# A change to a kernel

A Trainium2 kernel in raw Bass. Each change is traced through the code before it is run; then its result is given, and at the end why.

## The inputs

From the reference program:

~~~python
kernel_name = 'mk_prb_d1_jaxref_r8_9cd6d6'
~~~

The reference program's inputs, by name, type and shape:

~~~text
L0_attn_x: float32 [32, 256, 128]
L0_attn_W_x: float32 [256, 128]
L0_attn_b_x: float32 [256]
L0_attn_W_g: float32 [256, 128]
L0_attn_b_g: float32 [256]
L0_attn_conv_w: float32 [256, 1, 3]
L0_attn_conv_b: float32 [256]
L0_attn_A_raw: float32 [256, 16]
L0_attn_B_ssm: float32 [256, 16]
L0_attn_C_ssm: float32 [256, 16]
L0_attn_W_dt: float32 [256, 128]
L0_attn_b_dt: float32 [256]
L0_attn_W_out: float32 [128, 256]
L0_attn_b_out: float32 [128]
L0_attn_ln_g: float32 [128]
L0_attn_ln_b: float32 [128]
L0_ffn_W1: float32 [8, 128, 512]
L0_ffn_b1: float32 [8, 512]
L0_ffn_W2: float32 [8, 512, 128]
L0_ffn_b2: float32 [8, 128]
~~~

## The kernel

This version passes the check below. Parts that the changes do not touch are left out, as marked.

~~~python
from contextlib import ExitStack
import concourse.bass as bass
from concourse import mybir
ALU = mybir.AluOpType
ACT = mybir.ActivationFunctionType
AX_X = mybir.AxisListType.X
F32 = mybir.dt.float32
F32R = mybir.dt.float32r
BF16 = mybir.dt.bfloat16
I32 = mybir.dt.int32
U32 = mybir.dt.uint32
P = 128
Q = 32
NQ = P // Q
FT = 256
EPS = 1e-5
SOFT = 20.0
DT_MIN, DT_MAX = 0.001, 2.0
def ssm_moe_layer(nc, x, W_x, b_x, W_g, b_g, conv_w, conv_b, A_raw, B_ssm, C_ssm, W_dt, b_dt,
                  W_out, b_out, ln_g, ln_b, W1, b1, W2, b2, out):
    B, L, D = x.shape
    H, S = A_raw.shape
    E, _, DFF = W1.shape
    assert D == P and H % P == 0 and DFF % P == 0 and L % P == 0
    NTOK = B * L
    NT = NTOK // P
    HB = H // P
    KB = DFF // P
    NC = L // Q
    BC = B * NC
    CH = 512
    NCH = NTOK // CH
    TPC = CH // P
    NG = P // NQ
    NPAIR = HB * NG // 2
    PPB = NG // 2
    MAXT = (NTOK + E * (FT - 1)) // FT
    ROWS = (MAXT + 2) * FT
    QT = 4
    TQ = NT // QT
    NACT = 11
    GB = 4
    NGATE = B // GB
    FH = FT // P
    NPM = 6
    AVF = 3
    NYP = 8
    with ExitStack() as ctx:
        def sb(name, shape, dt=F32):
            return ctx.enter_context(nc.sbuf_tensor(name, shape, dt))
        def sem(name):
            return ctx.enter_context(nc.semaphore(name))
        xs_dram = nc.dram_tensor("sorted_tokens", [ROWS, D], F32).ap()
        ys_dram = nc.dram_tensor("sorted_outputs", [ROWS, D], F32).ap()
        RA = sb("RA", [P, NTOK])
        RB = sb("RB", [P, HB, NTOK])
        RC = sb("RC", [P, HB, NTOK])
        XN = RA[:, :].rearrange("p (t d) -> p t d", d=D)
        UT = [RA[:, :].rearrange("p (g c) -> p g c", g=NG), RC[:, 0, :].rearrange("p (g c) -> p g c", g=NG)]
        YT = [RC[:, 1, :], RA[:, :]]
        INTRA = RB[:, 0, :].rearrange("p (g m) -> p g m", m=P)
        NGRP = HB * NG
        INJ = RB[:, 1, 0:NGRP * NQ * S].rearrange("p (g m) -> p g m", m=NQ * S)
        READ = RB[:, 1, NGRP * NQ * S:NGRP * NQ * S + NPAIR * P].rearrange("p (r m) -> p r m", m=P)
        RR = sb("RR", [P, 7 * CH], F32R)
        xh = [RR[:, s * CH:(s + 1) * CH] for s in range(2)]
        xl = [RR[:, (2 + s) * CH:(3 + s) * CH] for s in range(2)]
        PW = RR[:, 4 * CH:4 * CH + 2 * 3 * HB * P].rearrange("p (v j m) -> p v j m", v=2, m=P)
        W1h = [RR[:, o * DFF:(o + 1) * DFF] for o in (0, 1, 4)]
        W1l = [RR[:, o * DFF:(o + 1) * DFF] for o in (2, 3, 5)]
        XT = RR[:, 6 * DFF:6 * DFF + 2 * FT]
        XTF = sb("XTF", [P, FT])
        AR = sb("AR", [P, 11 * CH])
        xin = [AR[:, s * CH:(s + 1) * CH].rearrange("p (t d) -> p t d", d=D) for s in range(2)]
        mb = [AR[:, (2 + s) * CH:(3 + s) * CH] for s in range(2)]
        eb = [AR[:, (4 + s) * CH:(5 + s) * CH] for s in range(2)]
        junk = AR[:, 6 * CH:7 * CH]
        W2S = [AR[:, s * DFF:(s + 1) * DFF].rearrange("p (k d) -> p k d", k=KB) for s in range(3)]
        W1RAW = [AR[:, 3 * CH:4 * CH], AR[:, 9 * CH:10 * CH], AR[:, 10 * CH:11 * CH]]
        def raw_slot(k):
            return k + 1 if k < 2 else 0 if k == 2 else k % 3
        def raw_loads(k):
            return sum(raw_slot(j) == raw_slot(k) for j in range(k + 1))
        HID = [AR[:, (4 + 2 * n) * CH:(6 + 2 * n) * CH].rearrange("p (k t) -> p k t", k=KB) for n in range(2)]
        XSIN = AR[:, 8 * CH:8 * CH + FT].rearrange("p (h d) -> p h d", h=FH)
        YSB = AR[:, 8 * CH + FT:9 * CH].rearrange("p (h d) -> p h d", h=FH)
        TG = AR[:, 9 * CH:11 * CH]
        identity = sb("identity", [P, P])
        vrows = sb("vrows", [8 + E * KB, P])
        VC = sb("VC", [P, 8 + E * KB])
        bx, bg, bdt, cb = (VC[:, 2 * n:2 * n + 2] for n in range(4))
        B1C = VC[:, 8:8 + E * KB].rearrange("p (e k) -> p e k", e=E)
        cw = sb("cw", [P, HB, 3])
# ... lines 94 to 127 left out
        FST = [sb(f"FST{k}", [P, 8, 6]) for k in range(2)]
        fs = [[sb(f"fs{n}_{k}", [P, 8]) for n in range(5)] for k in range(3)]
        o = [0]
        def carve(region, n, dt=F32):
            a = region[:, o[0]:o[0] + n]
            o[0] += n
            return a if dt == F32 else a.bitcast(dt)
        RC1 = RC[:, 1, :]
        ZERO = carve(RC1, 10 * D)
        ST = carve(RC1, NT * 6).rearrange("p (t k) -> p t k", k=6)
        lt = [carve(RC1, NT) for _ in range(12)]
        ti = carve(RC1, NT, I32)
        OH = carve(RC1, E * NT // 2, BF16)
        PI = carve(RC1, E * NT)
        PA = carve(RC1, E * NT)
        ONE = carve(RC1, E * NT)
        ULT = carve(RC1, P // 2, BF16)
        ONEB = carve(RC1, P // 2, BF16)
# ... lines 146 to 149 left out
        WRAW = carve(RC1, (3 * HB + HB) * D).rearrange("p (j d) -> p j d", d=D)
        NS2 = HB * S * (Q + 1)
        o[0] = 0
        EX = carve(RC1, NS2).rearrange("p (b s j) -> p b s j", b=HB, s=S)
        ER = carve(RC1, HB * S * Q).rearrange("p (b s j) -> p b s j", b=HB, s=S)
        KP = carve(RC1, HB * (2 * Q - 1)).rearrange("p (b j) -> p b j", b=HB)
        TA = carve(RC1, HB * (Q + 1) * Q)
        TB = carve(RC1, HB * (Q + 1) * Q)
        D0 = [AR[:, n * BC:(n + 1) * BC] for n in range(2)]
        SX = [AR[:, (2 + n) * BC:(3 + n) * BC] for n in range(2)]
        TB8 = 8
        NB8 = NT // TB8
        TC = TB8 * D
        def batch(region, k):
            return region[:, k * TC:(k + 1) * TC].rearrange("p (t d) -> p t d", d=D)
        NAR = NB8 // 2
        GA = [batch(AR[:, 2 * CH:], n) for n in range(NAR)] + [batch(RB[:, 0, 0:NTOK // 2], n) for n in range(NB8 - NAR)]
        TH = NTOK // 4
        VV = [batch(RB[:, 1, o4:], k) for o4 in (0, 2 * TH, TH, 3 * TH) for k in range(2)]
        assert NB8 == 8 and NG * P == NTOK // 2 and NG * NQ * S == NTOK // 4 and PPB * P == NTOK // 4
        PS = ctx.enter_context(nc.psum_tensor("PS", [P, 8, 512], F32))
        ps = [PS[:, n, :] for n in range(8)]
        lng_b = lng[:, :].rearrange("p (o d) -> p o d", o=1).broadcast_to([P, TB8, D])
        def vpsum(n, t):
            return ps[(2 * n + t // 4) % 8][:, (t % 4) * D:(t % 4 + 1) * D]
        s_x = [sem(f"x_loaded_{q}") for q in range(QT)]
        s_small = sem("small_loaded")
        s_wraw = sem("weights_loaded")
        s_const = sem("pool_constants")
        s_dve = sem("vector_chain")
        s_act = sem("scalar_chain")
        s_lnv = sem("variance_ready")
        s_lny = sem("rstd_estimate_ready")
        s_nmr = sem("scales_ready")
        s_nrm = sem("xn_quarter_ready_vector")
        s_nra = sem("xn_quarter_ready_scalar")
        s_wsh = sem("w1_high_ready")
        s_step = sem("pool_steps")
        s_step2 = sem("vector_steps")
        s_fg = sem("last_scaled")
        s_fp = sem("last_part_normalised_vector")
        s_actl = sem("last_log_ready")
        s_wt = sem("weights_transposed")
        s_wh = sem("weights_high_ready")
        s_wl = sem("weights_low_ready")
        s_vt = sem("vectors_transposed")
        s_vc = sem("vectors_ready")
        s_zero = sem("zero_tile_ready")
        s_fill = sem("sorted_tokens_cleared")
        s_oh = sem("one_hot_ready")
# ... lines 200 to 206 left out
        s_lo = [sem(f"chunk_low_ready_{s}") for s in range(2)]
        s_pr = [[sem(f"projected_{n}_{hb}") for hb in range(HB)] for n in ("dt", "u", "g")]
        s_min = [sem(f"clamped_ready_{hb}") for hb in range(HB)]
        s_dte = [sem(f"dt_bank_read_{hb}") for hb in range(HB)]
        s_ue = [sem(f"u_stored_{hb}") for hb in range(HB)]
        s_ge = [sem(f"z_stored_{hb}") for hb in range(HB)]
        s_exp = [sem(f"exp_ready_{hb}") for hb in range(HB)]
        s_ln = [sem(f"softplus_summed_{hb}") for hb in range(HB)]
        s_sig = sem("gate_piece_ready")
        s_asp = sem("a_softplus_input")
        s_asq = sem("a_softplus_done")
        s_earg = sem("exponents_ready")
        s_eexp = sem("decays_ready")
        s_jv = sem("iotas_ready")
        s_mat = sem("matrices_ready")
        s_w1 = [sem(f"w1_loaded_{s}") for s in range(3)]
        s_w2 = [sem(f"w2_loaded_{s}") for s in range(3)]
        s_ws = sem("w1_split")
        s_b2 = sem("b2_pair_ready")
        s_xs = sem("sorted_tile_loaded")
        s_tt = sem("sorted_tile_transposed")
        s_xtr = sem("sorted_tile_in_place")
        s_xlo = sem("sorted_tile_low_ready")
        s_m1 = [sem(f"expert_{n}_hidden") for n in "ab"]
        s_re = [sem(f"expert_{n}_relu") for n in "ab"]
        s_m2 = sem("expert_output_summed")
        s_ysb = sem("expert_output_in_sbuf")
        s_yad = sem("expert_bias_added")
# ... lines 235 to 258 left out
        ZR = 10
        XSR = ROWS // P
        NZ = -(-XSR // ZR)
        YR = (ROWS - NTOK) // P
# ... lines 263 to 273 left out
        NSMALL = len(small)
        def gate_cols(n):
            return slice(n * GB * L, (n + 1) * GB * L)
        def expert_bounds(eng):
            eng.wait_ge(s_bnd, 1)
            return [0] + [eng.value_load(tsi[0:1, e:e + 1], min_val=e, max_val=MAXT) for e in range(1, E + 1)]
        block = ctx.enter_context(nc.Block())
        @block.sync
        def _(sp):
            sp.sem_inc(s_yst, 16)
            for q in range(QT):
                sp.dma_start(XN[:, q * TQ:(q + 1) * TQ, :], x_v[:, q * TQ:(q + 1) * TQ, :]).then_inc(s_x[q], 16)
            for dst, src in small:
                sp.dma_start(dst, src, allow_slow_non_contiguous=True).then_inc(s_small, 16)
            sp.wait_ge(s_zero, 1)
            for n in range(NZ):
# ... lines 290 to 294 left out
            for k in range(2):
                sp.dma_start(W1RAW[raw_slot(k)], W1[k]).then_inc(s_w1[raw_slot(k)], 16)
            sp.wait_ge(s_nrm, 1)
            sp.wait_ge(s_nra, 1)
# ... lines 299 to 302 left out
            with sp.Fori(1, NCH // 2) as i:
                for s in range(2):
                    sp.wait_ge(s_xt[s], i)
                    sp.dma_start(xin[s], XN[:, bass.ds((i * 2 + s) * TPC, TPC), :]).then_inc(s_xin[s], 16)
            def load_w1(k):
                sp.dma_start(W1RAW[raw_slot(k)], W1[k % E]).then_inc(s_w1[raw_slot(k)], 16)
            def load_w2(k):
                sp.dma_start(W2S[k % 3], W2[k % E].rearrange("(k p) d -> p k d", p=P)).then_inc(s_w2[k % 3], 16)
                sp.dma_start(b2s[:, k % 3, :], b2[k % E:k % E + 1, :].broadcast_to([P, D])).then_inc(s_w2[k % 3], 16)
            bounds = expert_bounds(sp)
            sp.wait_ge(s_scat, 16 * NT)
            sp.dma_start(XSIN, xs_v[0]).then_inc(s_xs, 16)
            for s in range(2):
                sp.wait_ge(s_xt[s], NCH // 2)
                load_w2(s)
            sp.wait_ge(s_tt, 1)
            sp.dma_start(XSIN, xs_v[1]).then_inc(s_xs, 16)
            for hb in range(HB):
                sp.wait_ge(s_exp[hb], NCH)
                sp.wait_ge(s_dte[hb], NCH)
            load_w1(2)
            load_w2(2)
            w1_before = {1: [3], 2: [4, 5], 3: [6], 4: [7], 5: [8]}
            for g in range(E):
                if 1 <= g < E - 1:
                    sp.wait_ge(s_m2, bounds[g])
                    load_w2(g + 2)
                for k in w1_before.get(g, []):
                    if k == 4:
                        sp.wait_ge(s_earg, 1)
                    if k == 3 or k >= 6:
                        sp.wait_ge(s_ws, k if k == 3 else k - 2)
                    load_w1(k)
                with sp.Fori(bounds[g], bounds[g + 1]) as i:
                    sp.wait_ge(s_tt, i + 2)
                    sp.dma_start(XSIN, xs_v[bass.ds(i + 2, 1)].rearrange("o p h d -> p (o h) d")).then_inc(s_xs, 16)
                    sp.wait_ge(s_yad, i + 1)
                    sp.dma_start(ys_v[bass.ds(i, 1)].rearrange("o p h d -> p (o h) d"), YSB).then_inc(s_yst, 16)
            for n in range(NB8):
                if n % (NB8 // 2) == 0:
                    sp.wait_ge(s_yps, PPB if n == 0 else NPAIR)
                sp.dma_start(VV[n], x_v[:, n * TB8:(n + 1) * TB8, :]).then_inc(s_xr[n], 16)
            for n in range(NB8):
                if n == NB8 - 1:
                    sp.wait_ge(s_flast, 1)
                else:
                    sp.wait_ge(s_fo, n + 1)
                sp.dma_start(out_v[:, n * TB8:(n + 1) * TB8, :], VV[n]).then_inc(s_out, 16)
            sp.wait_ge(s_out, 16 * NB8)
        @block.gpsimd
        def _(pool):
            nc.gpsimd.memset(ZERO, 0.0).then_inc(s_zero, 1)
            nc.gpsimd.iota(jv[:, :], [[1, Q + 1]], base=0, channel_multiplier=0,
                           allow_small_or_imprecise_dtypes=True).then_inc(s_jv, 1)
            nc.gpsimd.iota(jr[:, :], [[-1, Q]], base=Q - 1, channel_multiplier=0,
                           allow_small_or_imprecise_dtypes=True).then_inc(s_jv, 1)
            nc.gpsimd.memset(identity[:, :], 0.0).then_inc(s_const, 1)
            nc.gpsimd.memset(ULT, 1.0).then_inc(s_const, 1)
            nc.gpsimd.memset(cmask[:, :], 1.0).then_inc(s_const, 1)
            pool.wait_ge(s_const, 3)
            nc.gpsimd.affine_select(out=identity[:, :], in_=identity[:, :], compare_op=ALU.not_equal, fill=1.0, base=0,
                                    pattern=[[-1, P]], channel_multiplier=1).then_inc(s_const, 1)
            nc.gpsimd.affine_select(out=ULT, in_=ULT, compare_op=ALU.is_gt, fill=0.0, base=0,
                                    pattern=[[1, P]], channel_multiplier=-1).then_inc(s_const, 1)
            nc.gpsimd.affine_select(out=cmask[:, :].rearrange("p (b c) -> p b c", c=NC),
                                    in_=cmask[:, :].rearrange("p (b c) -> p b c", c=NC), compare_op=ALU.is_gt,
                                    fill=0.0, base=0, pattern=[[0, B], [1, NC]], channel_multiplier=0).then_inc(s_const, 1)
            for q in range(QT):
                pool.wait_ge(s_nmr, q + 1)
                for t in range(q * TQ, (q + 1) * TQ - NACT):
                    ins = nc.gpsimd.tensor_scalar(XN[:, t, :], XN[:, t, :], mean[:, t:t + 1], rstd[:, t:t + 1],
                                                  ALU.subtract, ALU.mult)
                ins.then_inc(s_nrm, 1)
            pool.wait_ge(s_nrm, QT)
            pool.wait_ge(s_nra, QT)
            pool.wait_ge(s_pos, 1)
            pool.wait_ge(s_fill, 16 * (NZ + 2))
            for t in range(NT):
                nc.gpsimd.indirect_dma_start(out=xs_dram, out_offset=bass.IndirectOffsetOnAxis(ap=posi[:, t:t + 1], axis=0),
                                             in_=XN[:, t, :], in_offset=None).then_inc(s_scat, 16)
            def low_part(i):
                pool.wait_ge(s_xtr, i + 1)
                nc.gpsimd.tensor_tensor(XT[:, FT:2 * FT], XTF[:, :], XT[:, 0:FT].bitcast(F32), ALU.subtract
                                        ).then_inc(s_xlo, 1)
            bounds = expert_bounds(pool)
            low_part(0)
            for g in range(E):
                pool.wait_ge(s_w2[g % 3], 32 * (g // 3 + 1))
                pool.wait_ge(s_w2[(g + 1) % 3], 32 * ((g + 1) // 3 + 1))
                if g >= 1:
                    pool.wait_ge(s_yad, bounds[g])
                nc.gpsimd.tensor_tensor(b2p[:, :], b2s[:, g % 3, :], b2s[:, (g + 1) % 3, :], ALU.add).then_inc(s_b2, 1)
                pool.wait_ge(s_b2, 3 * g + 1)
                nc.gpsimd.tensor_scalar(b2p[:, :], b2p[:, :], 0.5, 0.0, ALU.mult, ALU.add).then_inc(s_b2, 1)
                pool.wait_ge(s_b2, 3 * g + 2)
                pool.wait_ge(s_small, 16 * NSMALL)
                nc.gpsimd.tensor_tensor(b2p[:, :], b2p[:, :], lnb[:, :], ALU.add).then_inc(s_b2, 1)
                pool.wait_ge(s_b2, 3 * g + 3)
                with pool.Fori(bounds[g], bounds[g + 1]) as i:
                    low_part(i + 1)
                    pool.wait_ge(s_ysb, i + 2)
                    nc.gpsimd.tensor_tensor(YSB, YSB, b2p[:, :].rearrange("p (o d) -> p o d", o=1).broadcast_to([P, FH, D]),
                                            ALU.add).then_inc(s_yad, 1)
            def gather(n):
                for t in range(TB8):
                    nc.gpsimd.indirect_dma_start(out=GA[n][:, t, :], out_offset=None, in_=ys_dram,
                                                 in_offset=bass.IndirectOffsetOnAxis(
                                                     ap=posi[:, n * TB8 + t:n * TB8 + t + 1], axis=0)).then_inc(s_gat[n], 16)
            def base(n):
                pool.wait_ge(s_gat[n], 16 * TB8)
                pool.wait_ge(s_xr[n], 16)
                nc.gpsimd.tensor_tensor(GA[n], GA[n], VV[n], ALU.add).then_inc(s_base, 1)
            pool.wait_ge(s_yst, bounds[E] * 16 + 16)
            pool.wait_ge(s_m2, bounds[E])
            pool.wait_ge(s_xs, bounds[E] * 16 + 32)
            pool.sem_inc(s_step, 1)
            pool.wait_ge(s_mat, 1)
            for n in range(NAR):
                gather(n)
            pool.wait_ge(s_yps, PPB)
            for n in range(NAR, NB8):
                gather(n)
# ... lines 425 to 427 left out
            for n in range(NAR, NB8):
                base(n)
            pool.wait_ge(s_base, NB8)
            for n in range(NB8 - 1):
                if n < NPM:
                    pool.wait_ge(s_fn, n + 1)
                    if n >= AVF:
                        pool.wait_ge(s_fp, n - AVF + 1)
                    nc.gpsimd.tensor_tensor(VV[n], VV[n], lng_b, ALU.mult).then_inc(s_fg, 1)
                pool.wait_ge(s_fg, n + 1)
                nc.gpsimd.tensor_tensor(VV[n], VV[n], GA[n], ALU.add).then_inc(s_fo, 1)
        @block.scalar
        def _(act):
            act.sem_inc(s_ysb, 1)
            nc.scalar.preload_act_table_set("natural_log_exp_and_others")
            act.dma_start(WRAW[:, 0:HB, :], W_dt.rearrange("(b p) d -> p b d", p=P)).then_inc(s_wraw, 16)
# ... lines 444 to 446 left out
            def quarter(q):
                act.wait_ge(s_lnv, q + 1)
                c = slice(q * TQ, (q + 1) * TQ)
                nc.scalar.activation(lt[5][:, c], lt[4][:, c], ACT.Ln).then_inc(s_act, 1)
                act.wait_ge(s_act, q + 1)
                nc.scalar.activation(lt[6][:, c], lt[5][:, c], ACT.Exp, scale=-0.5).then_inc(s_lny, 1)
            def normalise(q):
                act.wait_ge(s_nmr, q + 1)
                for t in range((q + 1) * TQ - NACT, (q + 1) * TQ):
                    ins = nc.scalar.activation(XN[:, t, :], XN[:, t, :], ACT.Identity, scale=rstd[:, t:t + 1],
                                               bias=nmr[:, t:t + 1])
                ins.then_inc(s_nra, 1)
# ... lines 459 to 466 left out
            def high(s, i):
                act.wait_ge(s_xt[s], i + 1)
                if not isinstance(i, int) or i:
                    act.wait_ge(s_pr[2][HB - 1], i * 2 + (s - 1))
                nc.scalar.activation(xh[s], ps[s], ACT.Copy).then_inc(s_hi[s], 1)
            def gate_input(c, odd):
                if odd:
                    act.wait_ge(s_pr[1][HB - 1], c + 1)
                    nc.scalar.activation(RB[:, HB - 1, bass.ds(c * CH, CH)], ps[4 + HB - 1], ACT.Identity,
                                         bias=bx[:, HB - 1:HB]).then_inc(s_ue[HB - 1], 1)
                for hb in range(HB):
                    act.wait_ge(s_pr[2][hb], c + 1)
                    nc.scalar.activation(RC[:, hb, bass.ds(c * CH, CH)], ps[6 + hb], ACT.Identity,
                                         bias=bg[:, hb:hb + 1]).then_inc(s_ge[hb], 1)
            def softplus(c, blocks=range(HB)):
                for hb in blocks:
                    act.wait_ge(s_min[hb], c + 1)
                    nc.scalar.activation(eb[hb], mb[hb], ACT.Exp).then_inc(s_exp[hb], 1)
                    act.wait_ge(s_exp[hb], c + 1)
                    nc.scalar.activation(eb[hb], eb[hb], ACT.Ln, bias=1.0, accum_out=acc1[:, hb, bass.ds(c, 1)]
                                         ).then_inc(s_ln[hb], 1)
# ... lines 488 to 493 left out
            act.wait_ge(s_vc, 1)
            bounds = expert_bounds(act)
            act.wait_ge(s_pos, 1)
            act.wait_ge(s_fill, 16 * (NZ + 2))
            softplus(0)
            high(0, 1)
            gate_input(0, False)
            softplus(1)
            with act.Fori(1, NCH // 2 - 1) as i:
                for s in range(2):
                    high(1 - s, i + s)
                    gate_input(i * 2 + (s - 1), s == 0)
                    softplus(i * 2 + s)
            high(1, NCH // 2 - 1)
            gate_input(NCH - 3, True)
            softplus(NCH - 2)
            gate_input(NCH - 2, False)
            def high_weights(k):
                act.wait_ge(s_w1[raw_slot(k)], 16)
                nc.scalar.activation(W1h[k], W1RAW[raw_slot(k)], ACT.Copy).then_inc(s_wsh, 1)
            high_weights(0)
            softplus(NCH - 1, [0])
            act.wait_ge(s_tt, 1)
            nc.scalar.activation(XTF[:, :], ps[0][:, 0:FT], ACT.Copy)
            act.wait_ge(s_pr[2][HB - 1], NCH)
            nc.scalar.activation(XT[:, 0:FT], ps[0][:, 0:FT], ACT.Copy).then_inc(s_xtr, 1)
            high_weights(1)
            gate_input(NCH - 1, True)
            softplus(NCH - 1, [1])
            nc.scalar.preload_act_table_set("sigmoid_and_others")
            NPIECE = HB * NGATE
            RCF = RC[:, :, :].rearrange("p b t -> p (b t)")
            def gate_piece(n):
                z = RCF[:, bass.ds(n * (GB * L), GB * L)]
                nc.scalar.activation(z, z, ACT.Sigmoid, scale=-1.0).then_inc(s_sig, 1)
            def place_tile(i):
                act.wait_ge(s_tt, i + 1)
                act.wait_ge(s_xlo, i)
                nc.scalar.activation(XTF[:, :], ps[4][:, 0:FT], ACT.Copy)
                nc.scalar.activation(XT[:, 0:FT], ps[4][:, 0:FT], ACT.Copy).then_inc(s_xtr, 1)
            for hb in range(HB):
# ... lines 535 to 537 left out
            for g in range(E):
                if g == 2:
                    with act.If(bounds[2] < NPIECE):
                        with act.Fori(bounds[2], NPIECE) as n:
                            gate_piece(n)
                    nc.scalar.preload_act_table_set("natural_log_exp_and_others")
                    act.wait_ge(s_earg, 1)
                    nc.scalar.activation(EX, EX, ACT.Exp)
                    nc.scalar.activation(ER, ER, ACT.Exp).then_inc(s_eexp, 1)
                with act.Fori(bounds[g], bounds[g + 1]) as i:
                    for n in range(2):
                        e = (g + n) % E
# ... lines 550 to 555 left out
                    if g < 2:
                        with act.If(i < NPIECE):
                            gate_piece(nc.s_assert_within(i, 0, NPIECE - 1, skip_runtime_bounds_check_because="the If"))
                    act.wait_ge(s_m2, i + 1)
                    act.wait_ge(s_yst, i * 16 + 16)
                    for h in range(FH):
                        ins = nc.scalar.activation(YSB[:, h, :], ps[5 + h][:, 0:D], ACT.Copy, scale=0.5)
                    ins.then_inc(s_ysb, 1)
            def again(n):
                act.wait_ge(s_base, n + 1)
                for t in range(TB8):
                    ti_ = n * TB8 + t
                    ins = nc.scalar.activation(VV[n][:, t, :], VV[n][:, t, :], ACT.Identity, scale=rstd[:, ti_:ti_ + 1],
                                               bias=nmr[:, ti_:ti_ + 1])
                ins.then_inc(s_xa, 1)
            AHEAD = 4
# ... lines 572 to 580 left out
            def apply(n):
                f = fs[n % 3]
                act.wait_ge(s_fr, n + 1)
                for t in range(TB8 if n < AVF else TB8 // 2):
                    ins = nc.scalar.activation(VV[n][:, t, :], vpsum(n, t), ACT.Identity,
                                               scale=f[3][:, t:t + 1], bias=f[4][:, t:t + 1])
                ins.then_inc(s_fn, 1)
# ... lines 588 to 599 left out
        def _(dve):
            count = [0]
            def link(ins):
                count[0] += 1
                ins.then_inc(s_dve, 1)
                dve.wait_ge(s_dve, count[0])
            V = nc.vector
# ... lines 607 to 613 left out
            def refine(v, y, a, b_):
                link(V.tensor_tensor(a, y, y, ALU.mult))
                link(V.tensor_tensor(b_, a, v, ALU.mult))
                link(V.tensor_scalar(a, b_, -0.5, 1.5, ALU.mult, ALU.add))
                link(V.tensor_tensor(y, y, a, ALU.mult))
            def variance(st, m, v, t1, t2):
                V.tensor_tensor(m, st[:, :, 1], st[:, :, 4], ALU.add)
                V.tensor_tensor(t1, st[:, :, 1], st[:, :, 4], ALU.subtract)
                link(V.tensor_tensor(v, st[:, :, 2], st[:, :, 5], ALU.add))
                link(V.scalar_tensor_tensor(t2, t1, 0.25, t1, ALU.mult, ALU.mult))
                V.tensor_scalar(m, m, 0.5, None, ALU.mult)
                link(V.scalar_tensor_tensor(t1, v, 1.0 / D, t2, ALU.mult, ALU.add))
            xd = lt[9][:, 0:2 * TQ].rearrange("p (t k) -> p t k", k=2)
            def statistics(q):
                c = slice(q * TQ, (q + 1) * TQ)
                dve.wait_ge(s_x[q], 16)
                for t in range(q * TQ, (q + 1) * TQ):
                    ins = V.bn_stats(ST[:, t, :], XN[:, t, :])
                link(ins)
                variance(ST[:, c, :], mean[:, c], lt[3][:, c], lt[1][:, c], lt[2][:, c])
                V.tensor_scalar(lt[4][:, c], lt[1][:, c], EPS, None, ALU.add).then_inc(s_lnv, 1)
            def scales(q):
                c = slice(q * TQ, (q + 1) * TQ)
                dve.wait_ge(s_lny, q + 1)
                link(V.tensor_copy(rstd[:, c], lt[6][:, c]))
                refine(lt[4][:, c], rstd[:, c], lt[7][:, c], lt[8][:, c])
                link(V.tensor_tensor(xd, XN[:, c, 0:2], mean[:, c].rearrange("p (t o) -> p t o", o=1).broadcast_to([P, TQ, 2]),
                                     ALU.subtract))
                V.scalar_tensor_tensor(nmr[:, c], mean[:, c], -1.0, rstd[:, c], ALU.mult, ALU.mult).then_inc(s_nmr, 1)
                link(V.tensor_tensor(xd, xd, rstd[:, c].rearrange("p (t o) -> p t o", o=1).broadcast_to([P, TQ, 2]),
                                     ALU.mult))
                link(V.tensor_tensor(lt[0][:, c], xd[:, :, 0], xd[:, :, 1], ALU.add))
# ... lines 646 to 667 left out
            def low(s, i):
                dve.wait_ge(s_hi[s], i + 1)
                V.tensor_tensor(xl[s], ps[s], xh[s].bitcast(F32), ALU.subtract).then_inc(s_lo[s], 1)
            dve.wait_ge(s_wh, 3 * HB)
            for n in range(3 * HB):
# ... lines 673 to 708 left out
            def clamp(c, hb):
                dve.wait_ge(s_pr[0][hb], c + 1)
                if not isinstance(c, int) or c:
                    dve.wait_ge(s_exp[hb], c)
                V.tensor_scalar(mb[hb], ps[2 + hb], bdt[:, hb:hb + 1], SOFT, ALU.add, ALU.min).then_inc(s_min[hb], 1)
                dve.wait_ge(s_min[hb], c + 1)
                V.scalar_tensor_tensor(junk, ps[2 + hb], bdt[:, hb:hb + 1], mb[hb], ALU.add, ALU.subtract,
                                       accum_out=acc2[:, hb, bass.ds(c, 1)]).then_inc(s_dte[hb], 1)
            def split_low(k):
                dve.wait_ge(s_wsh, k + 1)
                V.tensor_tensor(W1l[k % 3], W1RAW[raw_slot(k)], W1h[k % 3].bitcast(F32), ALU.subtract).then_inc(s_ws, 1)
            def step(s, i, last=False):
                c = i * 2 + s
                clamp(c, 0)
                if not last:
                    low(1 - s, i + s)
                clamp(c, 1)
                if last:
                    split_low(0)
                for hb in range(HB - s):
                    dve.wait_ge(s_pr[1][hb], c + 1)
                    V.tensor_scalar(RB[:, hb, bass.ds(c * CH, CH)], ps[4 + hb], bx[:, hb:hb + 1], None, ALU.add
                                    ).then_inc(s_ue[hb], 1)
            step(0, 0)
# ... lines 733 to 736 left out
            step(0, NCH // 2 - 1)
            step(1, NCH // 2 - 1, last=True)
            split_low(1)
            bounds = expert_bounds(dve)
            for hb in range(HB):
                dve.wait_ge(s_dte[hb], NCH)
                dve.wait_ge(s_ln[hb], NCH)
                dve.wait_ge(s_ue[hb], NCH)
            V.tensor_reduce(dtv[:, :, 0], acc1[:, :, :], AX_X, ALU.add)
            link(V.tensor_reduce(dtv[:, :, 1], acc2[:, :, :], AX_X, ALU.add))
            link(V.tensor_tensor(dtv[:, :, 0], dtv[:, :, 0], dtv[:, :, 1], ALU.add))
            link(V.tensor_scalar(dtv[:, :, 0], dtv[:, :, 0], 1.0 / NTOK, DT_MIN, ALU.mult, ALU.max))
            link(V.tensor_scalar(dtv[:, :, 0], dtv[:, :, 0], DT_MAX, None, ALU.min))
            dve.wait_ge(s_asq, 2)
            link(V.tensor_tensor(Aneg[:, :, :], sv[:, :, :], sv2[:, :, :], ALU.add))
            link(V.tensor_scalar(Aneg[:, :, :], Aneg[:, :, :], -1.0, None, ALU.mult))
            for hb in range(HB):
                link(V.tensor_scalar(aval[:, hb, :], Aneg[:, hb, :], dtv[:, hb, 0:1], None, ALU.mult))
            def split_weights(k):
                dve.wait_ge(s_w1[raw_slot(k)], 16 * raw_loads(k))
                if k >= 3:
                    dve.wait_ge(s_m2, bounds[k - 2])
                dve.sem_inc(s_step2, 1)
                V.tensor_copy(W1h[k % 3], W1RAW[raw_slot(k)]).then_inc(s_wsh, 1)
                split_low(k)
            dve.wait_ge(s_ws, 2)
            for hb in range(HB):
                for n in range(NGATE):
                    c = gate_cols(n)
                    u, z = RB[:, hb, c], RC[:, hb, c]
                    u3 = u.rearrange("p (b l) -> p b l", l=L)
                    t3 = TG.rearrange("p (b l) -> p b l", l=L)
                    link(V.tensor_scalar(TG, u, cwn[:, hb, 1:2], cbn[:, hb:hb + 1], ALU.mult, ALU.add))
                    link(V.scalar_tensor_tensor(t3[:, :, 1:L], u3[:, :, 0:L - 1], cwn[:, hb, 0:1], t3[:, :, 1:L],
                                                ALU.mult, ALU.add))
# ... lines 772 to 774 left out
                    link(V.tensor_tensor(TG, TG, z, ALU.mult))
                    link(V.tensor_tensor(z, u, TG, ALU.subtract))
                    if hb == 0 and n == 0:
                        dve.wait_ge(s_scat, 16 * NT)
                        dve.wait_ge(s_xin[0], 16 * NCH // 2)
                        dve.wait_ge(s_xin[1], 16 * NCH // 2)
                    w = GB * NC
                    link(V.transpose(UT[hb][:, :, n * w:(n + 1) * w].rearrange("p g c -> p c g"),
                                     z.rearrange("p (c i) -> p c i", i=Q)))
                    if hb == 0 and n == 0:
                        split_weights(2)
            dve.wait_ge(s_jv, 2)
            av = aval[:, :, :].rearrange("p b (s o) -> p b s o", o=1)
            for hb in range(HB):
                V.tensor_tensor(EX[:, hb], av[:, hb].broadcast_to([P, S, Q + 1]),
                                jv[:, :].rearrange("p (o j) -> p o j", o=1).broadcast_to([P, S, Q + 1]), ALU.mult)
                ins = V.tensor_tensor(ER[:, hb], av[:, hb].broadcast_to([P, S, Q]),
                                      jr[:, :].rearrange("p (o j) -> p o j", o=1).broadcast_to([P, S, Q]), ALU.mult)
            ins.then_inc(s_earg, 1)
            V.memset(INTRA.rearrange("p g m -> p (g m)"), 0.0)
            V.memset(INJ.rearrange("p g m -> p (g m)"), 0.0)
            V.memset(KP.rearrange("p b j -> p (b j)"), 0.0)
            V.memset(READ.rearrange("p g m -> p (g m)"), 0.0)
            dve.wait_ge(s_const, 6)
            link(V.tensor_copy(bop[:, :], bo[:, :]))
            link(V.tensor_tensor(bor[:, :], bo[:, :], bop[:, :], ALU.subtract))
            V.tensor_copy(bop[Q:2 * Q, :], bor[Q:2 * Q, :])
            link(V.tensor_copy(bop[2 * Q:, :], bor[2 * Q:, :]))
            link(V.tensor_tensor(bor[2 * Q:, :], bor[2 * Q:, :], bop[2 * Q:, :], ALU.subtract))
            link(V.tensor_copy(bop[2 * Q:, :], bor[2 * Q:, :]))
            link(V.tensor_reduce(half4[:, :, :], identity[:, :].rearrange("p (q h s) -> p h q s", q=NQ, h=2), AX_X, ALU.add))
            link(V.tensor_reduce(half[:, :], half4[:, :, :], AX_X, ALU.add))
            for k in range(3, E + 1):
                split_weights(k)
            dve.wait_ge(s_eexp, 1)
            V.tensor_scalar(sv[:, :, :], EX[:, :, :, 1], -1.0, None, ALU.add)
            link(V.tensor_scalar(sv2[:, :, :], Aneg[:, :, :], 1e-6, None, ALU.add))
            link(V.reciprocal(sv2[:, :, :], sv2[:, :, :]))
            link(V.tensor_tensor(sv[:, :, :], sv[:, :, :], sv2[:, :, :], ALU.mult))
            link(V.tensor_tensor(sv[:, :, :], sv[:, :, :], Bssm[:, :, :], ALU.mult))
            link(V.tensor_tensor(sv2[:, :, :], sv[:, :, :], Cssm[:, :, :], ALU.mult))
            KT = TA[:, 0:HB * Q * S].rearrange("p (b j s) -> p b j s", b=HB, s=S)
            for hb in range(HB):
                ins = V.tensor_tensor(KT[:, hb], EX[:, hb, :, 0:Q].rearrange("p s j -> p j s"),
                                      sv2[:, hb, :].rearrange("p (o s) -> p o s", o=1).broadcast_to([P, Q, S]), ALU.mult)
            link(ins)
# ... lines 821 to 823 left out
            TO = TA[:, 0:HB * Q * Q].rearrange("p (b i j) -> p b i j", b=HB, j=Q)
            TT = TB[:, 0:HB * Q * Q].rearrange("p (b g i) -> p b g i", b=HB, i=Q)
# ... lines 826 to 835 left out
            IE = TA[:, 0:HB * S * Q].rearrange("p (b s j) -> p b s j", b=HB, s=S)
            IT = TB[:, 0:HB * S * Q].rearrange("p (b g s) -> p b g s", b=HB, s=S)
# ... lines 838 to 848 left out
            RD = TA.rearrange("p (b i x) -> p b i x", b=HB, x=Q)
# ... lines 850 to 860 left out
            RT = TB.rearrange("p (r a i) -> p a r i", a=2, i=Q + 1)
# ... lines 862 to 869 left out
            link(V.tensor_tensor(A32[:, :], AP2[:, 0, :], AP2[:, 1, :], ALU.add))
            dve.wait_ge(s_re[0], bounds[E] * KB)
            for n in range(2):
                ins = V.memset(ps[n][:, 0:BC].rearrange("p (b c) -> p b c", c=NC)[:, :, 0], 0.0)
            ins.then_inc(s_mat, 1)
            def y_piece(hb, n):
                if n == 0:
                    dve.wait_ge(s_yev, (hb + 1) * PPB)
                w = BC // NYP
                V.transpose(YT[hb][:, n * w * Q:(n + 1) * w * Q].rearrange("p (c i) -> p c i", i=Q),
                            UT[hb][:, :, n * w:(n + 1) * w].rearrange("p g c -> p c g")).then_inc(s_ytr, 1)
            dve.wait_ge(s_m2, bounds[E])
            for r in range(NPAIR):
                if r >= 2:
# ... lines 884 to 892 left out
            def sums(n):
                st, f = FST[n % 2], fs[n % 3]
                for t in range(TB8):
                    if t % 4 == 0:
                        dve.wait_ge(s_po, 2 * n + t // 4 + 1)
                    ins = V.bn_stats(st[:, t, :], vpsum(n, t))
                link(ins)
                if n >= 3:
                    dve.wait_ge(s_fn, n - 2)
                variance(st[:, :, :], f[0][:, :], f[1][:, :], f[2][:, :], f[4][:, :])
                V.tensor_scalar(f[1][:, :], f[2][:, :], EPS, None, ALU.add).then_inc(s_fv, 1)
# ... lines 904 to 936 left out
        def _(pe):
            T = nc.tensor
# ... lines 939 to 943 left out
            R = 8 + E * KB
            T.transpose(ps[2][:, 0:R], vrows[:, :], identity[0:R, 0:R]).then_inc(s_vt, 1)
            pe.wait_ge(s_oh, 1)
            T.matmul(ps[6], ULT, OH, start=True, stop=True).then_inc(s_rank, 1)
            T.matmul(ps[7], ONEB, OH, start=True, stop=True).then_inc(s_rank, 1)
            def transpose_tile(i, bank):
                pe.wait_ge(s_xs, i * 16 + 16)
                for h in range(FH):
                    ins = T.transpose(ps[bank][:, h * P:(h + 1) * P], XSIN[:, h, :], identity[:, :])
                ins.then_inc(s_tt, 1)
            def transpose_chunk(s, i):
                pe.wait_ge(s_xin[s], (i + 1) * 16)
                if not isinstance(i, int) or i:
                    pe.wait_ge(s_lo[s], i)
                for t in range(TPC):
                    ins = T.transpose(ps[s][:, t * P:(t + 1) * P], xin[s][:, t, :], identity[:, :])
                ins.then_inc(s_xt[s], 1)
            def project(s, i, parts=range(3)):
                c = i * 2 + s
                pe.wait_ge(s_lo[s], i + 1)
                for j in parts:
                    free = (s_dte, s_ue, s_ge)[j]
                    for hb in range(HB):
                        if not isinstance(c, int) or c:
                            pe.wait_ge(free[hb], c)
                        n, bank = j * HB + hb, ps[2 + 2 * j + hb]
                        T.matmul(bank, PW[:, 0, n, :], xh[s], start=True, stop=False)
                        T.matmul(bank, PW[:, 0, n, :], xl[s], start=False, stop=False)
                        T.matmul(bank, PW[:, 1, n, :], xh[s], start=False, stop=True).then_inc(s_pr[j][hb], 1)
            pe.wait_ge(s_wl, 2)
            transpose_chunk(0, 0)
            transpose_chunk(1, 0)
            pe.wait_ge(s_vc, 1)
            project(0, 0, [0, 1])
            pe.wait_ge(s_pos, 1)
            project(0, 0, [2])
            bounds = expert_bounds(pe)
            transpose_chunk(0, 1)
            project(1, 0)
            with pe.Fori(1, NCH // 2 - 1) as i:
                transpose_chunk(1, i)
                project(0, i)
                transpose_chunk(0, i + 1)
                project(1, i)
            i = NCH // 2 - 1
            transpose_chunk(1, i)
            project(0, i)
            transpose_tile(0, 0)
            project(1, i)
            for hb in range(HB):
                pe.wait_ge(s_dte[hb], NCH)
            for g in range(E):
                if g == 0:
                    pe.wait_ge(s_ws, 1)
                    pe.wait_ge(s_w2[0], 32)
                with pe.Fori(bounds[g], bounds[g + 1]) as i:
                    pe.wait_ge(s_xlo, i + 1)
                    for n in range(2):
                        slot = (g + n) % 3
                        if n == 1:
                            pe.wait_ge(s_ws, g + 2)
                        for k in range(KB):
                            bank = ps[2 * n + k // 2][:, (k % 2) * FT:(k % 2 + 1) * FT]
                            w = slice(k * P, (k + 1) * P)
                            T.matmul(bank, W1h[slot][:, w], XT[:, 0:FT], start=True, stop=False)
                            T.matmul(bank, W1h[slot][:, w], XT[:, FT:2 * FT], start=False, stop=False)
                            T.matmul(bank, W1l[slot][:, w], XT[:, 0:FT], start=False, stop=True).then_inc(s_m1[n], 1)
                    if g == 0:
                        pe.wait_ge(s_ue[0], NCH)
                    transpose_tile(i + 1, 4)
                    if g == 0:
                        pe.wait_ge(s_ue[1], NCH)
                        pe.wait_ge(s_ge[0], NCH)
                    pe.wait_ge(s_ysb, i + 1)
                    for n in range(2):
# ... lines 1019 to 1021 left out
                        for k in range(KB):
                            pe.wait_ge(s_re[n], i * KB + (k + 1))
                            for h in range(FH):
                                ins = T.matmul(ps[5 + h][:, 0:D], HID[n][:, k, h * P:(h + 1) * P], W2S[slot][:, k, :],
                                               start=(n == 0 and k == 0), stop=(n == 1 and k == KB - 1))
                    ins.then_inc(s_m2, 1)
            pe.wait_ge(s_mat, 1)
            def inject(r):
                hb, rp = divmod(r, PPB)
                if r >= 2:
                    pe.wait_ge(s_scan, r - 1)
                for ab in range(2):
                    g = 2 * rp + ab
                    u = UT[hb][:, g, :].rearrange("p (b c) -> p b c", c=NC)[:, :, 0:NC - 1]
                    dst = ps[r % 2][64 * ab:64 * ab + 64, 0:BC].rearrange("p (b c) -> p b c", c=NC)[:, :, 1:NC]
                    ins = T.matmul(dst, INJ[:, hb * NG + g, :], u, start=True, stop=True)
                ins.then_inc(s_inj, 1)
            inject(0)
            for r in range(NPAIR):
# ... lines 1041 to 1045 left out
                if r == 1:
                    pe.wait_ge(s_xtr, bounds[E] + 1)
                    pe.wait_ge(s_ysb, bounds[E] + 1)
                banks = [ps[2 + 2 * (r % 3) + ab][:, 0:BC] for ab in range(2)]
                for ab in range(2):
                    g = 2 * rp + ab
                    T.matmul(banks[ab], INTRA[:, hb * NG + g, :], UT[hb][:, g, :], start=True, stop=False)
                pe.wait_ge(s_scan, r + 1)
                for ab in range(2):
                    rows = slice(64 * ab, 64 * ab + 64)
                    ins = T.matmul(banks[ab], READ[rows, r, :], SX[r % 2][rows, :], start=False, stop=True)
                ins.then_inc(s_yps, 1)
            pe.wait_ge(s_yev, NPAIR)
# ... lines 1059 to 1073 left out
_INS = ['x', 'W_x', 'b_x', 'W_g', 'b_g', 'conv_w', 'conv_b', 'A_raw', 'B_ssm', 'C_ssm', 'W_dt', 'b_dt', 'W_out', 'b_out',
        'ln_g', 'ln_b']
_INS = ['L0_attn_' + n for n in _INS] + ['L0_ffn_' + n for n in ('W1', 'b1', 'W2', 'b2')]
_OUTS = [((32, 256, 128), 'float32')]
def kernel(**inputs):
# ... lines 1079 to 1084 left out
    for name in _INS:
        a = _np.ascontiguousarray(inputs[name])
        arrays[f"in_{name}_dram"] = a
        args.append(nc.dram_tensor(f"in_{name}_dram", a.shape, _mybir.dt.from_np(a.dtype), kind="ExternalInput").ap())
    for i, (shape, dtype) in enumerate(_OUTS):
        dt = _mybir.dt.from_np(_np.dtype(dtype))
        args.append(nc.dram_tensor(f"out_{i}_dram", shape, dt, kind="ExternalOutput").ap())
# ... lines 1092 to 1096 left out
~~~

## The check

Each version is built for the chip and then run in the instruction-level simulator with its race detector on. The run must end, and the outputs must be finite and agree with the reference within bounds. A version can fail by a data race, a semaphore race, a deadlock, NaN or inf, wrong values, a read of memory that it has not written, or a refusal by the build. The simulator fills memory that was never written with NaN and refuses most reads of bytes that still belong to an earlier tile. The race detector takes semaphore waits and drains, with what follows from them, as order. Queue order serves between TensorE's matmuls and transposes, except in the row-tile case below; on another engine it does not order a compute instruction's write after an earlier compute instruction's read, whatever the distance. It also counts as data races, when nothing orders them, two engines on one PSUM bank and 32-partition quadrant, reads included; two matmuls from different row tiles of one tiling mode into one bank and quadrant; and two Pool instructions in which different Q7 cores both read or both write the same 16 partitions, the cores being counted from each operand's start partition. A wait on an engine's compute instruction covers its earlier compute instructions. Most reads of SBUF or PSUM bytes last written under another tensor's name are refused, padding included.

## Change 1, to the kernel above

~~~diff
--- before.py
+++ after.py
@@ -76,9 +76,10 @@
         eb = [AR[:, (4 + s) * CH:(5 + s) * CH] for s in range(2)]
         junk = AR[:, 6 * CH:7 * CH]
         W2S = [AR[:, s * DFF:(s + 1) * DFF].rearrange("p (k d) -> p k d", k=KB) for s in range(3)]
-        W1RAW = [AR[:, 3 * CH:4 * CH], AR[:, 9 * CH:10 * CH], AR[:, 10 * CH:11 * CH]]
+        RAWX = sb("RAWX", [P, DFF])
+        W1RAW = [AR[:, 3 * CH:4 * CH], AR[:, 9 * CH:10 * CH], AR[:, 10 * CH:11 * CH], RAWX[:, :]]
         def raw_slot(k):
-            return k + 1 if k < 2 else 0 if k == 2 else k % 3
+            return k + 1 if k < 2 else 0 if k % 2 == 0 else 3
         def raw_loads(k):
             return sum(raw_slot(j) == raw_slot(k) for j in range(k + 1))
         HID = [AR[:, (4 + 2 * n) * CH:(6 + 2 * n) * CH].rearrange("p (k t) -> p k t", k=KB) for n in range(2)]
@@ -219,7 +220,7 @@
         s_eexp = sem("decays_ready")
         s_jv = sem("iotas_ready")
         s_mat = sem("matrices_ready")
-        s_w1 = [sem(f"w1_loaded_{s}") for s in range(3)]
+        s_w1 = [sem(f"w1_loaded_{s}") for s in range(4)]
         s_w2 = [sem(f"w2_loaded_{s}") for s in range(3)]
         s_ws = sem("w1_split")
         s_b2 = sem("b2_pair_ready")
@@ -321,18 +322,15 @@
                 sp.wait_ge(s_exp[hb], NCH)
                 sp.wait_ge(s_dte[hb], NCH)
             load_w1(2)
+            load_w1(3)
             load_w2(2)
-            w1_before = {1: [3], 2: [4, 5], 3: [6], 4: [7], 5: [8]}
             for g in range(E):
                 if 1 <= g < E - 1:
                     sp.wait_ge(s_m2, bounds[g])
                     load_w2(g + 2)
-                for k in w1_before.get(g, []):
-                    if k == 4:
-                        sp.wait_ge(s_earg, 1)
-                    if k == 3 or k >= 6:
-                        sp.wait_ge(s_ws, k if k == 3 else k - 2)
-                    load_w1(k)
+                if 1 <= g <= E - 3:
+                    sp.wait_ge(s_ws, g + 2)
+                    load_w1(g + 3)
                 with sp.Fori(bounds[g], bounds[g + 1]) as i:
                     sp.wait_ge(s_tt, i + 2)
                     sp.dma_start(XSIN, xs_v[bass.ds(i + 2, 1)].rearrange("o p h d -> p (o h) d")).then_inc(s_xs, 16)
@@ -398,6 +396,14 @@
                 pool.wait_ge(s_small, 16 * NSMALL)
                 nc.gpsimd.tensor_tensor(b2p[:, :], b2p[:, :], lnb[:, :], ALU.add).then_inc(s_b2, 1)
                 pool.wait_ge(s_b2, 3 * g + 3)
+                if 1 <= g < E - 1:
+                    k = g + 2
+                    pool.wait_ge(s_m2, bounds[g])
+                    pool.wait_ge(s_w1[raw_slot(k)], 16 * raw_loads(k))
+                    nc.gpsimd.tensor_copy(W1h[k % 3], W1RAW[raw_slot(k)]).then_inc(s_wsh, 1)
+                    pool.wait_ge(s_wsh, k + 1)
+                    nc.gpsimd.tensor_tensor(W1l[k % 3], W1RAW[raw_slot(k)], W1h[k % 3].bitcast(F32), ALU.subtract
+                                            ).then_inc(s_ws, 1)
                 with pool.Fori(bounds[g], bounds[g + 1]) as i:
                     low_part(i + 1)
                     pool.wait_ge(s_ysb, i + 2)
@@ -513,13 +519,12 @@
                 nc.scalar.activation(W1h[k], W1RAW[raw_slot(k)], ACT.Copy).then_inc(s_wsh, 1)
             high_weights(0)
             softplus(NCH - 1, [0])
+            gate_input(NCH - 1, True)
+            high_weights(1)
+            softplus(NCH - 1, [1])
             act.wait_ge(s_tt, 1)
             nc.scalar.activation(XTF[:, :], ps[0][:, 0:FT], ACT.Copy)
-            act.wait_ge(s_pr[2][HB - 1], NCH)
             nc.scalar.activation(XT[:, 0:FT], ps[0][:, 0:FT], ACT.Copy).then_inc(s_xtr, 1)
-            high_weights(1)
-            gate_input(NCH - 1, True)
-            softplus(NCH - 1, [1])
             nc.scalar.preload_act_table_set("sigmoid_and_others")
             NPIECE = HB * NGATE
             RCF = RC[:, :, :].rearrange("p b t -> p (b t)")
@@ -754,9 +759,6 @@
                 link(V.tensor_scalar(aval[:, hb, :], Aneg[:, hb, :], dtv[:, hb, 0:1], None, ALU.mult))
             def split_weights(k):
                 dve.wait_ge(s_w1[raw_slot(k)], 16 * raw_loads(k))
-                if k >= 3:
-                    dve.wait_ge(s_m2, bounds[k - 2])
-                dve.sem_inc(s_step2, 1)
                 V.tensor_copy(W1h[k % 3], W1RAW[raw_slot(k)]).then_inc(s_wsh, 1)
                 split_low(k)
             dve.wait_ge(s_ws, 2)
@@ -804,8 +806,6 @@
             link(V.tensor_copy(bop[2 * Q:, :], bor[2 * Q:, :]))
             link(V.tensor_reduce(half4[:, :, :], identity[:, :].rearrange("p (q h s) -> p h q s", q=NQ, h=2), AX_X, ALU.add))
             link(V.tensor_reduce(half[:, :], half4[:, :, :], AX_X, ALU.add))
-            for k in range(3, E + 1):
-                split_weights(k)
             dve.wait_ge(s_eexp, 1)
             V.tensor_scalar(sv[:, :, :], EX[:, :, :, 1], -1.0, None, ALU.add)
             link(V.tensor_scalar(sv2[:, :, :], Aneg[:, :, :], 1e-6, None, ALU.add))
@@ -988,8 +988,8 @@
             i = NCH // 2 - 1
             transpose_chunk(1, i)
             project(0, i)
+            project(1, i)
             transpose_tile(0, 0)
-            project(1, i)
             for hb in range(HB):
                 pe.wait_ge(s_dte[hb], NCH)
             for g in range(E):
~~~

### Trace

1. The hunks, in order.
 - Layout: new `RAWX` [P, DFF], 2 KiB per partition. `W1RAW` gets a fourth slot. `raw_slot` becomes 1, 2, 0, 3, 0, 3, 0, 3, 0 for k = 0..8.
 - `s_w1`: four semaphores.
 - SP: `load_w1(3)` moves right after `load_w1(2)`. `w1_before` and its waits on `s_ws` and `s_earg` go. For 1 <= g <= E-3, a wait on `s_ws` >= g+2, then `load_w1(g+3)`.
 - Pool: for 1 <= g < E-1 it splits k = g+2 and increments `s_wsh` and `s_ws`.
 - ACT: the last chunk's gate input, `high_weights(1)` and softplus come before the first `XTF`/`XT` copies. The `s_pr[2]` wait goes.
 - DVE: the `s_m2` wait and `s_step2` increment leave `split_weights`; splits 3..E go.
 - PE: `project(1, i)` comes before `transpose_tile(0, 0)`.

2. Sizes. The old load table ends at k = 8, and the old split loop at k = E, so E = 8. NTOK = 32*256 = 8192. `W1RAW` slots of CH elements hold DFF columns, so DFF = 512 and KB = 4. `RAWX` adds 2048 bytes per partition. Printed large tensors are RA 32, RB 64, RC 64, RR 14, AR 22 and XTF 1 KiB, 197 KiB together. Lines 94 to 127 are left out, so a full total against about 208 KiB cannot be formed.

3. Slot indices. Slot 0 takes k = 2, 4, 6, 8 and slot 3 takes 3, 5, 7. `raw_loads(3)` = 1, `raw_loads(4)` = 2, `raw_loads(8)` = 4. `load_w1(8)` reads `W1[8 % 8]`, legal. `RAWX` is written by `load_w1(3)` under its own name before Pool waits on `s_w1[3]` >= 16 and reads it. This closes.

4. Does SP overwrite a slot too early by intended counts? At g=1, `s_ws` >= 3 should mean split 2 finished, then k=4 goes to slot 0. At g=2, `s_ws` >= 4 means split 3 finished, then k=5 goes to slot 3. At g=5, `s_ws` >= 7 covers split 6 and k=8 goes to slot 0. The numbers are right provided splits finish in index order. That premise is step 8.

5. ACT reorder. PW covers RR[2048:3584], and XT starts at RR[3072], inside PW. Is XT written before the last projection read PW? `gate_input(NCH - 1, True)` now comes first and waits `s_pr[2][hb]` >= NCH for both blocks, so the removed wait is covered. `high_weights(1)` writes RR[512:1024], which is `xh[1]`, also after that gate input. This closes.

6. Does the reorder hang? `project(1, last)` needs `s_lo[1]` = 8, from DVE `step(0, last)`, and the previous bank reads. `softplus(NCH-1, [1])` needs `clamp(c, 1)`, which comes before `split_low(0)` on DVE. `split_low(0)` needs `s_wsh` >= 1, already issued by ACT. `transpose_tile(0, 0)` then writes ps[0], whose last DVE read is covered by `s_lo[0]` waited in `project(0, last)`. SP's wait on `s_tt` >= 1 is not needed by any of these. No cycle.

7. Pool's block operand rules: `tensor_copy` and `tensor_tensor` here touch SBUF only. The copy and subtract are separated by `s_wsh` and use the same partitions. W1h[0] and W1l[0] at g=1 were read by PE in group 0; `pool.wait_ge(s_m2, bounds[g])` orders that. Progress: at g=2, k=4 needs SP's load after `s_ws` >= 3; at g=6, k=8 needs SP's g=5 load, after `s_ws` >= 7 from Pool at g=4. PE group 7 wants `s_ws` >= 9, and the total is 9. No hang by count.

8. The counters now have three writers: ACT raises `s_wsh` for 0 and 1, DVE for 2, Pool from 3. DVE raises `s_ws` for 0, 1, 2 and Pool from 3. Is Pool's k=3 ordered after DVE's k=2? Besides `s_small`, Pool at g=1 waits on:
 - `s_w2[1]` and `s_w2[2]` >= 32, loads SP issues with no wait on split 2;
 - `s_yad` >= `bounds[1]`, its own additions in group 0;
 - `s_b2`, its own;
 - `s_m2` >= `bounds[1]`, PE group 0;
 - `s_w1[3]` >= 16, the load SP now issues directly after `load_w1(2)`.
 Formerly load 3 waited `s_ws` >= 3, and one engine did both splits.

9. Could PE group 0 imply split 2? In it n=0 uses slot 0 after `s_ws` >= 1, and n=1 waits `s_ws` >= g+2 = 2. Split 2 is first demanded in group 1 with `s_ws` >= 3. ACT in group 0 makes gate pieces and YSB; its printed waits are `s_m2` and `s_yst`. Lines 550 to 555 and 1019 to 1021 are left out. The printed ones give no edge from split 2. DVE reaches `split_weights(2)` only after the first gate block: the convolution operations on `TG`, the products, `s_scat`, `s_xin`, and a transpose. The smallest `bounds[1]` the loads allow is 1, so Pool may arrive after a single tile.

10. Follow the counts with Pool early. `s_wsh` = 2 and `s_ws` = 2. Pool's copy of k=3 makes `s_wsh` = 3. DVE issues its `tensor_copy` for k=2 and then `dve.wait_ge(s_wsh, 3)` in `split_low(2)`. That wait can be met by Pool's increment while DVE's own copy is still in flight, so the subtract may read stale W1h[2]. The Trainium skill's VectorE page says the per-operation drain does not make a same-engine read after write safe without a semaphore.

11. `s_ws` is similar. Pool's `wait_ge(s_wsh, 4)` requires DVE's copy, but not DVE's subtract. Pool's subtract may therefore take `s_ws` to 3 before `W1l[2]` is written. PE group 1 then passes `s_ws` >= 3 and reads W1l[2] unready; SP passes the same value and loads k=4 over slot 0, which DVE still reads. Data races follow from the same ambiguity, but a wait that either increment can meet stands before them. From k=4 on Pool is the sole writer and SP's g=1 wait is behind it.

12. Remaining places. The removed `s_step2` increments have no printed waiter; whether an omitted line waits is not shown. The dropped `s_earg` wait guarded old slot 1 inside `TG`; slots 0 and 3 lie outside `TG`. GA[0] covers slot 0, but the gather follows `s_m2` >= `bounds[E]`, which needs `s_ws` >= 9. The last two close on printed lines.

13. Weighing: the slot arithmetic, ACT/PE reorder and progress hold. The fault is the missing order between DVE's split 2 and Pool's split 3 on shared `s_wsh` and `s_ws`. It exists without regard to which engine happens to be earlier, since no printed edge joins them. The forecast is a semaphore race first, with data races as its consequence; an unseen space total or waiter is the lesser risk.

Verdict before the run: it fails with a semaphore race (chance of passing: 9 in 100).

### Result

The version failed with a semaphore race.

~~~text
SemaphoreRace: Pool (I-793) increments semaphore 114:w1_high_ready from 3 to 4 and is not ordered after DVE (I-2707)'s wait for it >= 3, which can be met by DVE (I-2705) (incremented it to 3) and also by this update: on hardware the wait may pass after either.
~~~

## Trying a fix

Step 10 found this fault: DVE (I-2705) is the copy for k=2, I-2707 belongs to `split_low(2)` with its wait for 3, and Pool (I-793) is the copy for k=3. Pool needs `s_ws` >= 3 first, which also cures step 11.

~~~diff
--- before.py
+++ after.py
@@ -401,4 +401,5 @@
                     pool.wait_ge(s_m2, bounds[g])
                     pool.wait_ge(s_w1[raw_slot(k)], 16 * raw_loads(k))
+                    pool.wait_ge(s_ws, k)
                     nc.gpsimd.tensor_copy(W1h[k % 3], W1RAW[raw_slot(k)]).then_inc(s_wsh, 1)
                     pool.wait_ge(s_wsh, k + 1)
~~~

At k=3 only DVE can raise `s_ws` to 3, and that subtract follows its wait on `s_wsh`, so both Pool increments come after it. Later waits name Pool's own earlier split. DVE's split 2 needs no Pool work of group 1, and PE group 1 already demands count 3, so a cycle is unlikely. A removed `s_m2` wait that a left-out line relied on, or space, remains the risk; passing is more likely. Chance of passing: 83 in 100.

The patched version passed the check.

The run confirms that `pool.wait_ge(s_ws, k)` closes the fault in the simulator; the patched version was not run on a chip. It cures by adding order, and `RAWX` and Pool's splits stay. Pool gives up starting split 3 while DVE's split 2 is open. From k = 4 the wait names Pool's own previous subtract, order this fault did not need and no run tested alone. No other printed place needs the same mend.

## Why change 1 failed

The rule behind the message, for a `>=` wait on +1 increments that its engine does not yet know landed, as here: an increment that the wait did not count must be ordered after that wait, or after the increments it counted. Before the change, DVE did both splits in program order, waiting for its own copy before each subtract, and SP issued load 3 after `s_ws` >= 3.

A chip could be harmed, on a schedule not run: PE could read `W1l[2]` early, and SP could overwrite slot 0.

The trace in hindsight. The forecast was right. Steps 8 to 10 decided it. The message shows Pool going 3 to 4, step 10 the other order; both are the same ambiguity.

Step 11 is false in "From k=4 on Pool is the sole writer": SP's `s_ws` >= 3 can be met by Pool's own split 3, so DVE's split 2 subtract may still be outstanding and raise `s_ws` later.

The patched version closes that second hole too. Steps 2, 9 and 12 left doubts on omitted lines: the space total, lines 550 to 555 and 1019 to 1021, and a waiter on `s_step2`. The message confirms the missing order; the patched version's pass closes space and progress, as it keeps `RAWX` and the removals.

To carry over. When part of a sequence of splits moves to another engine but keeps the old counting semaphores, check that each increment on the new engine is ordered after every wait that does not count it, or after the increments that such a wait counts; matching totals do not supply that order.
